# A change to a kernel

A Trainium2 kernel in raw Bass. Each change is traced through the code before it is run; then its result is given, and at the end why.

## The inputs

The reference program's inputs, by name, type and shape:

~~~text
x: float32 [2, 128, 64, 64]
L0_conv_qkv_w: float32 [2, 384, 128]
L0_conv_qkv_b: float32 [2, 384]
L0_conv_rpb: float32 [2, 4, 13, 13]
L0_conv_proj_w: float32 [2, 128, 128]
L0_conv_proj_b: float32 [2, 128]
L0_conv_ln_g: float32 [128]
L0_conv_ln_b: float32 [128]
L1_conv_w_qkv: float32 [384, 128]
L1_conv_w_kernel: float32 [36, 96]
L1_conv_b_kernel: float32 [36]
L1_conv_w_proj: float32 [128, 128]
L1_conv_alpha: float32 []
L1_conv_beta: float32 []
L2_attn_Wq: float32 [128, 128]
L2_attn_bq: float32 [128]
L2_attn_Wk: float32 [128, 128]
L2_attn_bk: float32 [128]
L2_attn_Wv: float32 [128, 128]
L2_attn_bv: float32 [128]
L2_ffn_sigma: float32 [16]
L2_ffn_phi: float32 [4096, 16]
L2_ffn_M_u: float32 [4, 3, 128, 128]
L2_ffn_M_phi_plus: float32 [4, 16, 128, 128]
L2_ffn_M_phi_minus: float32 [4, 16, 128, 128]
L2_ffn_log_weights: float32 [4]
L2_ffn_gumbel: float32 [4]
L3_attn_Wq: float32 [128, 128]
L3_attn_Wk: float32 [128, 128]
L3_attn_Wv: float32 [128, 128]
L3_ffn_router_w: float32 [128, 8]
L3_ffn_router_b: float32 [8]
L3_ffn_expert_w: float32 [8, 128, 128]
L3_ffn_expert_b: float32 [8, 128]
~~~

## The kernel

This version passes the check below. Parts that the changes do not touch are left out, as marked.

~~~python
from contextlib import ExitStack, contextmanager
import numpy as np
import concourse.bass as bass
from concourse import mybir
F32 = mybir.dt.float32
F32R = mybir.dt.float32r
ALU = mybir.AluOpType
ACT = mybir.ActivationFunctionType
AX = mybir.AxisListType
ds = bass.ds
B, C, H, W = 2, 128, 64, 64
L = H * W
N = B * L
CH = 512
NCH = L // CH
TPC = CH // 128
HEADS, HD = 4, 32
GN_GROUP = 4
KW = 7
QR, QC = 8, 16
RR, RC = QR + KW - 1, QC + KW - 1
NKEY = RR * RC
# ... lines 23 to 28 left out
NF = 16
R = 64
NB = L // R
SLOTS = NB
SPB = 8
MOE = 8
# ... lines 35 to 51 left out
def allocator(nc, ctx, tag):
    sb = lambda n, s, dtype=F32: ctx.enter_context(nc.sbuf_tensor(n + tag, s, dtype))
    pb = lambda n, s: ctx.enter_context(nc.psum_tensor(n + tag, s, F32))
# ... lines 55 to 60 left out
def load_and_group_norm(nc, T, first):
    X, Y = T["X"], T["Y"]
    with ExitStack() as ctx:
        sb, pb = allocator(nc, ctx, "_0" if first else "_1")
        stats = sb("gn_stats", [128, B, NCH, 6])
        mv = sb("gn_mv", [128, B, 2])
        mom = sb("gn_mom", [128, B, 2])
        grp = sb("gn_grp", [128, B, 2])
        var = sb("gn_var", [128, B])
        rstd = sb("gn_rstd", [128, B])
        ps = pb("gn_ps", [128, CH])
        S = Stage(nc, ctx, [("x_loaded", B * NCH // 2), "const_loaded", "stats_done", "aggr_done", "sq_done", "mom_done",
                            "grp_in_psum", "grp_done", "gvar_a", "gvar_b", "sd_done", "rstd_done"])
        with S.block() as block:
# ... lines 75 to 84 left out
            def _(e):
                if first:
                    loads = [(T["ident"], T["c_ident"]), (T["gmat"], T["c_gmat"]), (T["eps"], T["c_eps"])]
                    for dst, src in loads:
                        e.dma_start(dst[:, :], src).then_inc(S["const_loaded"], 16)
                    e.wait_ge(S["const_loaded"], 16 * len(loads))
                e.wait_ge(S["gvar_b"], 1)
                e.activation(var[:, :], var[:, :], ACT.Sqrt, bias=T["eps"][:, 0:1]).then_inc(S["sd_done"], 1)
# ... lines 93 to 100 left out
            def _(e):
                if first:
                    e.wait_ge(S["const_loaded"], 48)
                    rows = L // 128
# ... lines 105 to 109 left out
                for b in range(B):
                    for c in range(NCH):
                        if first and c % 2 == 0:
                            e.wait_ge(S["x_loaded"][(b * NCH + c) // 2], 16)
                        at = b * L + c * CH
                        e.bn_stats(stats[:, b, c, :], X[:, at:at + CH]).then_inc(S["stats_done"], 1)
# ... lines 116 to 119 left out
                e.tensor_tensor(mom[:, :, 1], mv[:, :, 0], mv[:, :, 0], ALU.mult).then_inc(S["sq_done"], 1)
                e.wait_ge(S["sq_done"], 1)
                e.tensor_tensor(mom[:, :, 1], mom[:, :, 1], mv[:, :, 1], ALU.add)
                e.tensor_copy(mom[:, :, 0], mv[:, :, 0]).then_inc(S["mom_done"], 1)
                e.wait_ge(S["grp_in_psum"], 1)
                e.tensor_copy(grp[:, :, :].rearrange("p b m -> p (b m)"), ps[:, 0:2 * B]).then_inc(S["grp_done"], 1)
                e.wait_ge(S["grp_done"], 1)
                e.tensor_tensor(var[:, :], grp[:, :, 0], grp[:, :, 0], ALU.mult).then_inc(S["gvar_a"], 1)
                e.wait_ge(S["gvar_a"], 1)
                e.tensor_tensor(var[:, :], grp[:, :, 1], var[:, :], ALU.subtract).then_inc(S["gvar_b"], 1)
# ... lines 130 to 135 left out
def neighbourhood_attention(nc, T):
    X, Y = T["X"], T["Y"]
    Yrows = Y[:, :].rearrange("p (r c) -> p r c", c=W)
    scale = -float(HD) ** -0.5
    QS = 4
    WIN = QS + KW - 1
    NK = WIN * WIN
    SUB, BANDS = W // QS, H // QS
    UNITS = SUB // 4
    PER = 2 * BANDS
    PASSES = [(layer, b) for layer in range(2) for b in range(B)]
    G = PER * len(PASSES)
    STEPS = 3 * NCH
    NQ, NS, NP, NV = 3, 3, 2, 4
    RUN = (WIN - 1) * RC + WIN
    PARTS = 4
    PROWS = H // PARTS
    start_of = lambda i: min(max(QS * i - KW // 2, 0), H - WIN)
    def place(g):
        n, t = divmod(g, PER)
        return n, t // 2, t % 2
    def step_slot(m):
        n, i = divmod(m, STEPS)
        return (n - 1) * PER + 4 + i
    with ExitStack() as ctx:
        sb, pb = allocator(nc, ctx, "_na")
        stats = sb("gn_stats", [128, B, NCH, 6])
        mv, mom, grp = (sb("gn_" + n, [128, B, 2]) for n in ("mv", "mom", "grp"))
# ... lines 164 to 174 stand in the diff
        v_out = [sb(f"na_vo{i}", [128, TPC, VW]) for i in range(2)]
        v_in = [sb(f"na_v{i}", [128, 2 * UNITS, VW]) for i in range(NV)]
        q_masked = [sb(f"na_qm{i}", [128, 2 * UNITS, HEADS, QS * QS]) for i in range(NQ)]
        s_sb = [sb(f"na_s{i}", [128, UNITS, NK]) for i in range(NS)]
        nmax = sb("na_nmax", [128, NS, UNITS])
        p_sb = [sb(f"na_p{i}", [128, UNITS, NK]) for i in range(NP)]
        pt_sb = [sb(f"na_pt{i}", [128, UNITS, 128]) for i in range(2)]
# ... lines 182 to 212 stand in the diff
                def group(n, part):
                    for i in range(2):
                        e.wait_ge(S["v_stored"][i], 16 * ((n * NCH + 2 * part) // 2 + 1))
                    rows = slice(part * PROWS, (part + 1) * PROWS)
                    V = T["v_dram"][n].rearrange("(r c) d -> r c d", c=W)[rows]
                    windows = T["v_windows"][n, rows]
                    for k in range(WIN):
                        first = QS - KW // 2 + k
                        e.dma_start(windows[:, k, 1:SUB - 1, :], V[:, first:first + QS * (SUB - 3) + 1:QS, :])\
                            .then_inc(S["v_grouped"][part], 16)
                    e.dma_start(windows[:, :, 0, :], V[:, 0:WIN, :]).then_inc(S["v_grouped"][part], 16)
                    e.dma_start(windows[:, :, SUB - 1, :], V[:, W - WIN:W, :]).then_inc(S["v_grouped"][part], 16)
                def load(g):
                    n, r, half = place(g)
                    k0 = start_of(r)
                    for part in range((k0 + WIN - 1) // PROWS + 1):
                        e.wait_ge(S["v_grouped"][part], 16 * (WIN + 2) * (n + 1))
                    if g >= NV:
                        e.wait_ge(S["o_in_psum"], g - NV + 1)
                    e.dma_start(v_in[g % NV][0:NK, :, :],
                                T["v_windows"][n, k0:k0 + WIN, :, half * 2 * UNITS:(half + 1) * 2 * UNITS, :]
                                .rearrange("r k s d -> (r k) s d")).then_inc(S["v_loaded"][g % NV], 16)
                for b in range(B):
# ... lines 236 to 258 stand in the diff
                                group(n, part)
            @block.tensor
            def _(e):
                def project_inputs(m):
                    n, i = divmod(m, STEPS)
                    u, k = divmod(i, 3)
                    layer, b = PASSES[n]
                    back = m - 4 if m < STEPS else m - 1
                    if back >= 0:
                        e.wait_ge(S[("k_out", "v_out", "q_out")[back % 3]], back // 3 + 1)
                    if n >= B and i == 0:
                        e.wait_ge(S["s_in_psum"], PER * (n - B + 1))
                    if n >= B and k == 0:
                        e.wait_ge(S["y_written"], (n - B) * BANDS + 2 * (u + 1))
                    if n < B and k == 0:
# ... lines 274 to 287 stand in the diff
                    e.wait_ge(S["q_masked"], g + 1)
                    e.wait_ge(S["k_out"], n * NCH + (k0 + WIN - 1) // 8 + 1)
                    if g >= 2:
                        e.wait_ge(S["s_biased"], g - 1)
                    for s in range(2 * UNITS):
                        c0, side = start_of(half * 2 * UNITS + s), s % 2 * 64
                        mm = e.matmul(psS[g % 2][side:side + 64, s // 2 * NK:(s // 2 + 1) * NK],
                                      q_masked[g % NQ][:, s, :, :].rearrange("p h q -> p (h q)"),
                                      Krows[PASSES[n][1]][:, k0:k0 + WIN, c0:c0 + WIN], start=True, stop=True)
                    mm.then_inc(S["s_in_psum"], 1)
# ... lines 298 to 304 left out
                def values(g):
                    e.wait_ge(S["pt_copied"], g + 1)
                    e.wait_ge(S["v_loaded"][g % NV], 16 * (g // NV + 1))
                    if g >= 1:
                        e.wait_ge(S["o_masked"], g)
                    for s in range(2 * UNITS):
                        u, side = s // 2, s % 2 * 64
                        mm = e.matmul(psO[side:side + 64, u // 2, u % 2 * 129:(u % 2 + 1) * 129],
                                      pt_sb[g % 2][0:NK, u, side:side + 64], v_in[g % NV][0:NK, s, 0:129],
# ... lines 314 to 359 stand in the diff
            def _(e):
                def keep(m):
                    n, i = divmod(m, STEPS)
                    u, k = divmod(i, 3)
                    layer, b = PASSES[n]
# ... lines 365 to 375 stand in the diff
                    e.wait_ge(S["v_out"], i + 1)
                    e.dma_start(T["v_dram"][n, u * CH:(u + 1) * CH, :].rearrange("(j p) c -> p j c", p=128),
                                v_out[i % 2][:, :, :]).then_inc(S["v_stored"][i % 2], 16)
                def exponentials(g):
                    e.wait_ge(S["s_shifted"], g + 1)
                    if g >= NP:
                        e.wait_ge(S["pt_in_psum"], g - NP + 1)
                    e.activation(p_sb[g % NP][:, :, :], s_sb[g % NS][:, :, :], ACT.Exp, scale=-1.0).then_inc(S["p_done"], 1)
                def copy_turned(g):
                    e.wait_ge(S["pt_in_psum"], g + 1)
                    if g >= 2:
# ... lines 387 to 410 stand in the diff
                e.wait_ge(S["w_loaded"], 16 * WLOADS)
                e.wait_ge(S["bq_done"], 1)
                for m in range(STEPS):
# ... lines 414 to 431 stand in the diff
                    n, i = divmod(m, STEPS)
                    u, k = divmod(i, 3)
                    if k != 1:
                        return
                    at = n * NCH + u
                    e.wait_ge(S["v_in_psum"], at + 1)
                    if at >= 2:
                        e.wait_ge(S["v_stored"][at % 2], 16 * (at // 2))
                    e.tensor_tensor(v_out[at % 2][:, :, 0:128], bank_of(m)[:, :].rearrange("p (j c) -> p j c", j=TPC),
# ... lines 441 to 456 stand in the diff
                    n, r, half = place(g)
                    kind = 0 if r == 0 else 2 if r == BANDS - 1 else 1
                    e.wait_ge(S["s_in_psum"], g + 1)
                    if g >= NS:
                        e.wait_ge(S["p_done"], g - NS + 1)
                    e.tensor_tensor(s_sb[g % NS][:, :, :].rearrange("p u k -> p (u k)"), psS[g % 2][:, 0:UNITS * NK],
                                    table[PASSES[n][0]][:, kind, half:half + UNITS, :].rearrange("p u k -> p (u k)"), ALU.add)\
# ... lines 464 to 466 left out
                def take_values(g):
                    e.wait_ge(S["o_in_psum"], g + 1)
                    e.reciprocal(rinv[:, g % 2, :].rearrange("p (a b) -> p a b", a=2),
                                 psO[:, :, 0:258].rearrange("p a (b c) -> p a b c", b=2)[:, :, :, 128]).then_inc(S["rinv_done"], 1)
                    if g >= 2:
                        e.wait_ge(S["f_in_psum"], g - 1)
                    e.tensor_tensor(o_own[g % 2][:, :, :].rearrange("p (a b) c -> p a b c", a=2),
                                    psO[:, :, 0:258].rearrange("p a (b c) -> p a b c", b=2)[:, :, :, 0:128],
                                    own_head[:, :].unsqueeze(1).unsqueeze(1).to_broadcast([128, 2, 2, 128]), ALU.mult)\
                        .then_inc(S["o_masked"], 1)
                    e.wait_ge(S["rinv_done"], g + 1)
# ... lines 478 to 484 stand in the diff
                e.memset(T["mean_row"][:, 127:128], 1.0 / C)
                e.tensor_scalar(T["centre"][:, :], T["ident"][:, :], 1.0 / C, None, ALU.subtract)
                e.tensor_tensor(T["pick_row"][:, :], T["ident"][:, 0:rows], T["ident"][:, rows:2 * rows], ALU.add)
                parts = T["ident"][:, :].rearrange("p (s h q) -> p s h q", s=2, h=HEADS)
                e.tensor_reduce(fold[:, :].rearrange("p (s q) -> p s q", s=2), parts.rearrange("p s h q -> p s q h"),
                                AX.X, ALU.add).then_inc(S["fold_done"], 1)
                e.tensor_reduce(row_head[:, :], parts.rearrange("p s h q -> p h s q"), AX.XY, ALU.add)\
                    .then_inc(S["row_head_done"], 1)
                e.wait_ge(S["row_head_done"], 1)
                e.tensor_copy(own_head[:, :].rearrange("p (h d) -> p h d", h=HEADS),
                              row_head[:, :].unsqueeze(2).to_broadcast([128, HEADS, HD])).then_inc(S["fold_done"], 1)
                for i in range(2):
                    op = e.memset(v_out[i][:, :, 128:VW], 1.0)
                for b in range(B):
                    for c in range(NCH):
                        if c % 2 == 0:
                            e.wait_ge(S["x_loaded"][(b * NCH + c) // 2], 16)
                        at = b * L + c * CH
                        e.bn_stats(stats[:, b, c, :], X[:, at:at + CH]).then_inc(S["stats_done"], 1)
                e.wait_ge(S["stats_done"], B * NCH)
                for b in range(B):
                    e.bn_aggr(mv[:, b, :], stats[:, b, :, :].rearrange("p c s -> p (c s)")).then_inc(S["aggr_done"], 1)
                e.wait_ge(S["aggr_done"], B)
                e.tensor_tensor(mom[:, :, 1], mv[:, :, 0], mv[:, :, 0], ALU.mult).then_inc(S["sq_done"], 1)
                e.wait_ge(S["sq_done"], 1)
# ... lines 510 to 516 stand in the diff
                e.tensor_tensor(var[:, :], grp[:, :, 1], var[:, :], ALU.subtract).then_inc(S["gvar_b"], 1)
                e.wait_ge(S["sd_done"], 1)
                e.reciprocal(rstd[:, :], var[:, :]).then_inc(S["rstd_done"], 1)
                e.wait_ge(S["rstd_done"], 1)
                for c in range(NCH // 2):
                    at = slice(c * 1024, (c + 1) * 1024)
# ... lines 523 to 531 stand in the diff
                for g in range(G + 2):
                    if g >= 2:
                        take_values(g - 2)
                    if g + 2 < G:
                        add_bias(g + 2)
# ... lines 537 to 544 stand in the diff
                    n, r, half = place(g)
# ... lines 546 to 560 stand in the diff
                    at = slice(L + c * 1024, L + (c + 1) * 1024)
                    e.tensor_scalar(Y[:, at], X[:, at], grp[:, 1, 0:1], rstd[:, 1:2], ALU.subtract, ALU.mult)\
                        .then_inc(S["normed"][1], 1)
                def shift(g):
                    e.wait_ge(S["s_max"], g + 1)
                    e.tensor_tensor(s_sb[g % NS][:, :, :], s_sb[g % NS][:, :, :],
                                    nmax[:, g % NS, :].unsqueeze(2).to_broadcast([128, UNITS, NK]), ALU.subtract)\
# ... lines 568 to 574 left out
def layer_norm_channels(nc, T, src, dst, tag, affine=None):
    X, NT = T["X"], L // 128
# ... lines 577 to 579 left out
    with ExitStack() as ctx:
        sb, pb = allocator(nc, ctx, "_" + tag)
# ... lines 582 to 584 left out
        rows = [sb(f"ln_rows{b}", [128, 128], F32R) for b in range(B)]
# ... lines 586 to 589 left out
        S = Stage(nc, ctx, ["c_in_psum", "squared", "centred", "v_summed", "sd_done", "rstd_done", "rows_high",
                            "rows_done", "r_in_psum", "scaled", "z_done"])
        with S.block() as block:
            @block.tensor
            def _(e):
# ... lines 595 to 600 left out
                def variance(c):
                    b, u = divmod(c, NCH)
                    e.wait_ge(S["squared"], c + 1)
                    for j in range(TPC):
                        t = u * TPC + j
                        mm = e.matmul(psV[b][:, :], T["mean_row"][:, 127 - t:255 - t], sq[c % 3][:, j * 128:(j + 1) * 128],
                                      start=(t == 0), stop=(t == NT - 1))
                    mm.then_inc(S["v_summed"], 1)
                def spread(c):
# ... lines 610 to 613 left out
                    for j in range(TPC):
                        t = u * TPC + j
                        mm = e.matmul(psR[c % 3][:, j * 128:(j + 1) * 128],
                                      T["pick_row"][:, t:t + 1].to_broadcast([128, 128]), rows[b][:, :],
                                      start=True, stop=True)
                    mm.then_inc(S["r_in_psum"], 1)
# ... lines 620 to 665 left out
def norm_into_residual(nc, T):
    with ExitStack() as ctx:
        sb, _ = allocator(nc, ctx, "_l0")
        gain, bias = sb("ln_g", [128, 1]), sb("ln_b", [128, 1])
        S = Stage(nc, ctx, ["ln_loaded"])
# ... lines 671 to 677 left out
def conv_attention(nc, T):
    X, Y = T["X"], T["Y"]
    KH = K2 * HEADS
# ... lines 681 to 684 left out
    with ExitStack() as ctx:
        sb, pb = allocator(nc, ctx, "_c3")
# ... lines 687 to 696 left out
        with ExitStack() as inner:
# ... lines 698 to 701 left out
            ps = [[pbi(f"c3_ps{p}{i}", [128, CH]) for i in range(3)] for p in "kv"]
# ... lines 703 to 705 left out
            with P.block() as block:
                @block.sync
                def _(e):
                    e.dma_start(wqkv[:, :, :], T["c3_wqkv"]).then_inc(P["qkv_loaded"], 16)
                    loads = [(wker[:, :, :], T["c3_wker"]),
# ... lines 711 to 719 left out
                def _(e):
# ... lines 721 to 730 left out
                    for c in range(NC2):
                        keys_values(c)
                        if c == 3:
                            e.wait_ge(P["w_turned_copied"], 1)
                            e.wait_ge(P["beta_done"], 1)
                            for p in range(3):
                                mm = e.matmul(ps_eff[:, :], w_turned[:, p, :], wker[:, p, :], start=(p == 0), stop=(p == 2))
# ... lines 738 to 763 left out
                    e.tensor_scalar(alpha_ident[:, :], T["ident"][:, :], alpha[:, 0:1], None, ALU.mult)
# ... lines 765 to 770 left out
                        e.tensor_copy(compact[:, i * 3 * HEADS:(i + 1) * 3 * HEADS], T["ident"][:, 32 * i:32 * i + 3 * HEADS])
# ... lines 772 to 782 left out
        psL, psLt, psW, psP, psQ = (pb(n, [128, CH]) for n in ("c3_psL", "c3_psLt", "c3_psW", "c3_psP", "c3_psQ"))
        psB = [pb(f"c3_psB{i}", [128, CH]) for i in range(3)]
# ... lines 785 to 790 left out
        S = Stage(nc, ctx, ["q_in_psum3", "q_copied3", "prod_p", "prod_d", "scored", "l_copied", "lt_in_psum", "max_done",
                            "sub_done", "exp_done", "sum_done", "ri_done", "attn_done", "w_in_psum", "w_high", "w_split",
                            "spread", "m_done", "acc_done", "proj_in_psum3", "x_added"])
        steps = range(-2, NC2)
        inside = lambda c: 0 <= c < NC2
        NQ = len(parts)
        with S.block() as block:
            @block.tensor
            def _(e):
# ... lines 800 to 803 left out
                def score(c, i):
# ... lines 805 to 808 left out
                    for j in range(3):
                        k = 3 * j + i
                        buf = prod_pool[pool_count(c, k) % NPP] if k in pool_k else prod_dve[dve_count(c, k) % NPD]
                        mm = e.matmul(psL[32 * j:32 * (j + 1), :], hsum[:, i, :], buf[:, :], start=(i == 0), stop=(i == 2))
# ... lines 813 to 838 left out
                def project(c, h):
                    e.wait_ge(S["acc_done"], summed(c, parts[h][-1]))
                    if c >= 1 and h == 0:
                        e.wait_ge(S["x_added"], c)
                    e.matmul(psP[:, :], wproj[:, :], acc[h][:, :], start=(h == 0), stop=(h == NQ - 1)).then_inc(S["proj_in_psum3"], 1)
# ... lines 844 to 983 left out
def linear_attention(nc, T):
    X, Y = T["X"], T["Y"]
    with ExitStack() as ctx:
        sb, pb = allocator(nc, ctx, "_la")
        w, bias = sb("la_w", [128, 3, 128]), sb("la_b", [128, 3])
# ... lines 989 to 1002 left out
        S = Stage(nc, ctx, ["k_in_psum_l", "v_in_psum_l", "k_copied", "kv_done", "kv_summed", "bqkv_done",
                            "q_in_psum_l", "q_scaled", "q_added"])
# ... lines 1005 to 1055 left out
        sb, _ = allocator(nc, ctx, "_mix")
# ... lines 1057 to 1059 left out
        raw = [sb(f"mx_raw{i}", [128, 4, NF // 2 * 128]) for i in range(2)]
        raw_u = sb("mx_rawu", [128, 4, 3 * 128])
        mixed = [sb(f"mx_mixed{i}", [128, NF // 2, 128]) for i in range(2)]
        S = Stage(nc, ctx, ["small_loaded", ("mat_loaded", 4), "mu_loaded", "chain", "sig_done", "acc_step",
                            "high_done", "split_done"])
# ... lines 1065 to 1151 left out
def spectral_inputs(nc, T, G):
    PC = 2048
    with ExitStack() as ctx:
        sb, pb = allocator(nc, ctx, "_fwd")
# ... lines 1156 to 1160 left out
        ps = [pb(f"fw_ps{i}", [128, CH]) for i in range(4)]
        NP = B * 128 * R // PC
        S = Stage(nc, ctx, ["u_stored", ("u_loaded", 4), "fwd_loaded", "phi_loaded", "f_in_psum", "f_copied",
                            ("piece_stored", NP), "filt_stored"])
# ... lines 1165 to 1222 left out
                    e.tensor_copy(dst, src).then_inc(S["f_copied"], 1)
def spectral_slots(nc, T, G):
    NE = 4 * 4
    NPV = 6
    AHEAD = 2
    with ExitStack() as ctx:
        sb, pb = allocator(nc, ctx, "_slot")
# ... lines 1230 to 1238 left out
        S = Stage(nc, ctx, [("slot_loaded", SPB + AHEAD), "u_high", "u_split", "f_high", "f_split", "f_used", "v_high", "v_split",
                            "v_in_psum_s", "y_minus", "y_sum", ("y_stored", SPB)])
        signs = G["sign"][:, 0:1]
        def load(e, u, slot):
            uh = T["u_hat"].rearrange("(g i) (b d s) -> g i b d s", i=2, b=B, s=R)
            for b in range(B):
                src = uh[ds(slot, 1), :, b, :, :].rearrange("g i d s -> d (g i) s")
                e.dma_start(u_raw[u % AHEAD][:, b, :, :], src).then_inc(S["slot_loaded"][u], 16)
            for part in range(2):
                row = T["filt_hat"][ds(slot * 2 + part, 1), :, :, :]
                src = bass.AP(row.tensor, row.offset, [[1, R], [2 * R, NF * 2], [1, R]])
                e.dma_start(f_raw[u % AHEAD][part * R:(part + 1) * R, :, :, :].rearrange("p k o r -> p (k o) r"), src)\
                    .then_inc(S["slot_loaded"][u], 16)
# ... lines 1252 to 1354 left out
def spectral_inverse(nc, T):
    PC, NP = 2048, 8
    with ExitStack() as ctx:
        sb, pb = allocator(nc, ctx, "_inv")
# ... lines 1359 to 1361 left out
        ps = [pb(f"iv_ps{i}", [128, CH]) for i in range(4)]
        S = Stage(nc, ctx, ["inv_loaded", ("yh_loaded", NP), "i_in_psum", "i_act", "i_dve", ("o_stored", NP)])
# ... lines 1364 to 1404 left out
def autoregressive(nc, T, G):
    X = T["X"]
    with ExitStack() as ctx:
        _, pb = allocator(nc, ctx, "_ar")
        ps = [pb(f"ar_ps{i}", [128, CH]) for i in range(2)]
        S = Stage(nc, ctx, ["ar_in_psum", "ar_added"])
# ... lines 1411 to 1429 left out
def spectral_output(nc, T, G):
    X = T["X"]
    with ExitStack() as ctx:
        sb, pb = allocator(nc, ctx, "_so")
        o_in = [sb(f"so_o{i}", [128, TPC, 128]) for i in range(NCH)]
        ps = [pb(f"so_ps{i}", [128, CH]) for i in range(2)]
        S = Stage(nc, ctx, [("seq_loaded", NCH), "so_in_psum", "so_added"])
# ... lines 1437 to 1462 left out
def spectral_bank(nc, T):
    with ExitStack() as ctx:
        sb, _ = allocator(nc, ctx, "_sp")
        G = {"sign": sb("sp_sign", [128, 1]), "keep": sb("sp_keep", [128, NCH])}
        for part in "hl":
# ... lines 1468 to 1480 left out
def causal_attention(nc, T):
    X, Y = T["X"], T["Y"]
    NT = L // 128
    scale = float(C) ** -0.5
    with ExitStack() as ctx:
        sb, pb = allocator(nc, ctx, "_ca")
# ... lines 1487 to 1502 left out
        o_sb = [sb(f"ca_o{i}", [128, 128]) for i in range(2)]
        ps = [pb(f"ca_ps{i}", [128, CH]) for i in range(8)]
        psS, psT, psO, psX = ps[0:3], ps[3:5], ps[5:7], ps[7]
# ... lines 1506 to 1509 left out
        S = Stage(nc, ctx, ["s_in_psum_c", "s_copied", "nmax_done", "p_done_c", "pt_in_psum_c", "pt_act", "pt_dve", "pv_piece",
                            "pv_done", "ri_done_c", "o_scaled_c", "ox_in_psum", "x_added_c"])
# ... lines 1512 to 1671 left out
def experts(nc, T):
    X, Y = T["X"], T["Y"]
# ... lines 1674 to 1678 left out
        sb, pb = allocator(nc, ctx, "_ex")
# ... lines 1680 to 1690 left out
        psL, psT = pb("ex_psL", [128, CH]), pb("ex_psT", [128, CH])
        psG = [pb(f"ex_psG{i}", [128, CH]) for i in range(NG)]
        psO = [pb(f"ex_psO{i}", [128, CH]) for i in range(2)]
# ... lines 1694 to 1708 left out
                e.tensor_tensor(pick[:, :], T["ident"][:, 0:MOE], T["ident"][:, MOE:2 * MOE], ALU.add)
# ... lines 1710 to 1715 left out
        S = Stage(nc, ctx, ["l_in_psum_e", "l_taken", "gate_chain", "lg_shifted", "exp_done_e", "g_ready", "gt_in_psum",
                            "gt_copied", "g_spread", "z_gated", "e_summed", "out_done", ("out_stored", NC2)])
# ... lines 1718 to 1857 left out
def build_program(nc, T):
# ... lines 1859 to 1866 left out
    with ExitStack() as ctx:
        sb = lambda n, s: ctx.enter_context(nc.sbuf_tensor(n, s, F32))
        X = T["X"] = sb("X", [128, N])
        T["ident"], T["gmat"], T["eps"] = sb("ident", [128, 128]), sb("gmat", [128, 128]), sb("eps", [128, 1])
# ... lines 1871 to 1873 left out
        with nc.sbuf_tensor("Y", [128, N], F32) as Y:
# ... lines 1875 to 1882 left out
        with nc.sbuf_tensor("Y2", [128, N], F32) as Y:
# ... lines 1884 to 1891 left out
    at = np.zeros((9, 128, NKEY), np.int64)
# ... lines 1893 to 1900 left out
        inside = (k >= start) & (k < start + KW)
        return np.clip(k - q + KW - 1, 0, 2 * KW - 2), inside
    for rk in range(3):
        ri, rin = axis(QR, RR, row_rel[rk], rk, H)
        for ck in range(3):
# ... lines 1906 to 1914 left out
    at, mask = _window_tables()
# ... lines 1916 to 1933 left out
    both = np.zeros((B, B, NB, 2 * SLOTS))
    for b in range(B):
        both[b, b] = fwd.reshape(NB, 2 * SLOTS)
# ... lines 1937 to 1960 left out
    c, at = _constants()
# ... lines 1962 to 1972 left out
    wk = f("L1_conv_w_kernel").reshape(HEADS, K2, 3 * C // HEADS)
    col = np.zeros((3 * C, 128), np.float32)
# ... lines 1975 to 1978 left out
    bk = np.zeros((128, 1), np.float32)
# ... lines 1980 to 1988 left out
    rows = np.zeros((128, NF, 2 * R), np.float32)
    for blk in range(NB):
        rows[blk] = phi[:, blk * R + 1:blk * R + 1 + 2 * R]
# ... lines 1992 to 2009 left out
    T = {n[3:]: nc.dram_tensor(n, v.shape, _mybir.dt.from_np(v.dtype), kind="ExternalInput").ap()
         for n, v in arrays.items()}
# ... lines 2012 to 2015 left out
~~~

## The check

Each version is built for the chip and then run in the instruction-level simulator with its race detector on. The run must end, and the outputs must be finite and agree with the reference within bounds. A version can fail by a data race, a semaphore race, a deadlock, NaN or inf, wrong values, a read of memory that it has not written, or a refusal by the build. The simulator fills memory that was never written with NaN and refuses most reads of bytes that still belong to an earlier tile. The race detector takes semaphore waits and drains, with what follows from them, as order. Queue order serves between TensorE's matmuls and transposes, except in the row-tile case below; on another engine it does not order a compute instruction's write after an earlier compute instruction's read, whatever the distance. It also counts as data races, when nothing orders them, two engines on one PSUM bank and 32-partition quadrant, reads included; two matmuls from different row tiles of one tiling mode into one bank and quadrant; and two Pool instructions in which different Q7 cores both read or both write the same 16 partitions, the cores being counted from each operand's start partition. A wait on an engine's compute instruction covers its earlier compute instructions. Most reads of SBUF or PSUM bytes last written under another tensor's name are refused, padding included.

## Change 1, to the kernel above

~~~diff
--- before.py
+++ after.py
@@ -164,11 +164,14 @@
         var, rstd = sb("gn_var", [128, B]), sb("gn_rstd", [128, B])
         K_img = [sb(f"na_K{b}", [128, L]) for b in range(B)]
         Krows = [K[:, :].rearrange("p (r c) -> p r c", c=W) for K in K_img]
-        raw_bias = [sb(f"na_rawbias{layer}", [128, 3, 2, WIN * RC]) for layer in range(2)]
-        raw_mask = sb("na_rawmask", [128, 3, 2, WIN * RC])
+        raw_bias, raw_mask = sb("na_rawbias", [128, 3, HEADS * NKEY]), sb("na_rawmask", [128, 3, NKEY])
+        pick_all = sb("na_pickall", [128, 128])
+        pick_head = [sb(f"na_pick{layer}", [128, 11 * 16]) for layer in range(2)]
         table = [sb(f"na_table{layer}", [128, 3, UNITS + 1, NK]) for layer in range(2)]
-        wq, wk, wv, wp = ([sb(f"na_w{k}{layer}", [128, 128]) for layer in range(2)] for k in "qkvp")
-        bq, bk, bp = ([sb(f"na_b{k}{layer}", [128, 1]) for layer in range(2)] for k in "qkp")
+        weights = [sb(f"na_w{layer}", [128, 4, 128]) for layer in range(2)]
+        wq, wk, wv, wp = ([weights[layer][:, i, :] for layer in range(2)] for i in range(4))
+        biases = sb("na_b", [128, 2, 4])
+        bq, bk, bp = ([biases[:, layer, i:i + 1] for layer in range(2)] for i in (0, 1, 3))
         bv = [sb(f"na_bv{layer}", [128, 128]) for layer in range(2)]
         headmask, row_head = sb("na_headmask", [128, HEADS]), sb("na_rowhead", [128, HEADS])
         own_head, fold = sb("na_own", [128, 128]), sb("na_fold", [128, 32])
@@ -182,31 +185,31 @@
         rinv = sb("na_rinv", [128, 2, UNITS])
         folds = [sb(f"na_folds{i}", [128, UNITS, 32]) for i in range(2)]
         o_own = [sb(f"na_oo{i}", [128, UNITS, 128]) for i in range(2)]
+        o_rows = sb("na_or", [128, 128])
         o_sb = [sb(f"na_o{i}", [128, 256]) for i in range(2)]
         psS = [pb(f"na_psS{i}", [128, CH]) for i in range(2)]
         psT, psKV = pb("na_psT", [128, CH]), pb("na_psKV", [128, CH])
         psO = pb("na_psO", [128, 2, CH])
-        psF = [pb(f"na_psF{i}", [128, CH]) for i in range(2)]
-        bank_of = lambda m: (psKV, psT, psF[0], psF[1])[m % 4] if m < STEPS else psKV
+        psA, psP = pb("na_psA", [128, CH]), pb("na_psP", [128, CH])
+        bank_of = lambda m: (psKV, psT, psA, psP)[m % 4] if m < STEPS else psKV
+        psB = lambda rk: psO[:, 0, :] if rk == 2 else psS[rk][:, :]
         S = Stage(nc, ctx, [("x_loaded", B * NCH // 2), "const_loaded", "stats_done", "aggr_done", "sq_done", "mom_done",
                             "grp_in_psum", "grp_done", "gvar_a", "gvar_b", "sd_done", "rstd_done", ("normed", B),
-                            "w_loaded", "mask_loaded", ("bias_loaded", 2), "row_head_done", "fold_done", "bq_done", "tables_done",
+                            "w_loaded", "mask_loaded", ("bias_loaded", 2), "pick_zero", "pick_done", "row_head_done", "fold_done",
+                            "bq_done", "table_in_psum", "tables_done",
                             "k_in_psum", "v_in_psum", "q_in_psum", "k_out", "v_out", "q_out", ("v_stored", 2),
                             ("v_grouped", PARTS), ("v_loaded", NV), "q_masked", "s_in_psum", "s_biased", "s_max", "s_shifted", "p_done",
                             "pt_in_psum", "pt_copied", "o_in_psum", "rinv_done", "fold_scaled", "o_masked", "f_in_psum",
-                            "f_copied", "proj_in_psum", "y_written"])
-        WLOADS, RLOADS = 17, 48
-        def raw_loads(dst, src):
-            for rk in range(3):
-                for s in range(2):
-                    for inner in range(2):
-                        ck = 1 if inner else 2 * s
-                        dr, dc = QR - QS if rk == 2 else 0, QC - QS if ck == 2 else 0
-                        at = dr * RC + dc
-                        for h in range(HEADS):
-                            row = s * 64 + h * 16
-                            yield (dst[row:row + 16, rk, inner, 0:RUN],
-                                   src(3 * rk + ck, h).rearrange("(r c) k -> r c k", c=QC)[dr:dr + QS, dc:dc + QS, at:at + RUN])
+                            "f_copied", "ot_in_psum", "ot_copied", "proj_in_psum", "y_written"])
+        WLOADS = 6
+        def raw_loads(dst, src, first):
+            for kind in range(9):
+                rk, ck = divmod(kind, 3)
+                dr, dc = QR - QS if rk == 2 else 0, QC - QS if ck == 2 else 0
+                rows, at = src(kind), dr * RC + dc
+                n = rows.shape[1] - at
+                yield (dst[32 * rk + first:32 * rk + first + 16, ck, 0:n],
+                       rows.rearrange("(r c) k -> r c k", c=QC)[dr:dr + QS, dc:dc + QS, at:at + n])
         with S.block() as block:
             @block.sync
             def _(e):
@@ -236,23 +239,22 @@
                     for c in range(NCH // 2):
                         e.dma_start(X[:, b * L + c * 1024:b * L + (c + 1) * 1024],
                                     T["x"][b, :, c * 1024:(c + 1) * 1024]).then_inc(S["x_loaded"][b * NCH // 2 + c], 16)
-                loads = [(w[layer][:, :], T["na_w"][layer, i, :, :]) for layer in range(2) for i, w in enumerate((wq, wk, wv, wp))]
-                loads += [(x[layer][:, :], T["na_b"][layer, i, :].unsqueeze(1)) for layer in range(2) for i, x in ((0, bq), (1, bk), (3, bp))]
+                loads = [(weights[0][:, :, :], T["na_w"][0].rearrange("k p c -> p k c")),
+                         (headmask[:, :], T["c_hsum"][:, 0, 0:HEADS])]
                 loads += [(bv[layer][:, :], T["na_b"][layer, 2, :].partition_broadcast(128)) for layer in range(2)]
-                loads += [(headmask[:, :], T["c_hsum"][:, 0, 0:HEADS])]
+                loads += [(weights[1][:, :, :], T["na_w"][1].rearrange("k p c -> p k c"))]
+                e.dma_start(biases[:, :, :].rearrange("p l k -> p (l k)"), T["na_b"].rearrange("l k c -> c (l k)"),
+                            allow_slow_non_contiguous=True).then_inc(S["w_loaded"], 16)
                 for dst, src in loads:
                     e.dma_start(dst, src).then_inc(S["w_loaded"], 16)
-                for dst, src in raw_loads(raw_bias[0], lambda kind, h: T["na_bias"][0, kind, :, h, :]):
-                    e.dma_start(dst, src).then_inc(S["bias_loaded"][0], 16)
-                for part in range(PARTS):
-                    group(0, part)
-                    if part == 0:
-                        for g in range(NV):
-                            load(g)
-                for dst, src in raw_loads(raw_bias[1], lambda kind, h: T["na_bias"][1, kind, :, h, :]):
-                    e.dma_start(dst, src).then_inc(S["bias_loaded"][1], 16)
+                group(0, 0)
+                for g in range(NV):
+                    load(g)
+                group(0, 1)
                 for g in range(NV, G):
                     load(g)
+                    if g in (NV + 1, NV + 5):
+                        group(0, 2 + g // (NV + 5))
                     for n in range(1, len(PASSES)):
                         for part in range(PARTS):
                             if step_slot(n * STEPS + 6 * part + 5) + 4 == g:
@@ -274,14 +276,14 @@
                         e.wait_ge(S["normed"][b], u // 2 + 1)
                     ps, y = bank_of(m), Y[:, b * L + u * CH:b * L + (u + 1) * CH]
                     if k == 0:
-                        e.matmul(ps[:, :], wk[layer][:, :], y, start=True, stop=True).then_inc(S["k_in_psum"], 1)
+                        e.matmul(ps[:, :], wk[layer], y, start=True, stop=True).then_inc(S["k_in_psum"], 1)
                     if k == 1:
                         for j in range(TPC):
-                            mm = e.matmul(ps[:, j * 128:(j + 1) * 128], y[:, j * 128:(j + 1) * 128], wv[layer][:, :],
+                            mm = e.matmul(ps[:, j * 128:(j + 1) * 128], y[:, j * 128:(j + 1) * 128], wv[layer],
                                           start=True, stop=True)
                         mm.then_inc(S["v_in_psum"], 1)
                     if k == 2:
-                        e.matmul(ps[:, :], wq[layer][:, :], y, start=True, stop=True).then_inc(S["q_in_psum"], 1)
+                        e.matmul(ps[:, :], wq[layer], y, start=True, stop=True).then_inc(S["q_in_psum"], 1)
                 def scores(g):
                     n, r, half = place(g)
                     k0 = start_of(r)
@@ -314,46 +316,73 @@
                                       start=True, stop=True)
                     mm.then_inc(S["o_in_psum"], 1)
                 def fold_heads(g):
-                    j, half = divmod(g, 2)
                     e.wait_ge(S["fold_scaled"], g + 1)
                     e.wait_ge(S["o_masked"], g + 1)
-                    if j >= 2 and half == 0:
-                        e.wait_ge(S["y_written"], j - 1)
+                    if g >= 1:
+                        e.wait_ge(S["ot_copied"], g)
                     for u in range(UNITS):
-                        at = half * 128 + u * 32
-                        mm = e.matmul(psF[j % 2][:, at:at + 32], o_own[g % 2][:, u, :], folds[g % 2][:, u, :],
+                        mm = e.matmul(psA[32 * u:32 * u + 32, 0:128], folds[g % 2][:, u, :], o_own[g % 2][:, u, :],
                                       start=True, stop=True)
                     mm.then_inc(S["f_in_psum"], 1)
+                def turn_output(g):
+                    e.wait_ge(S["f_copied"], g + 1)
+                    e.transpose(psA[:, 128:256], o_rows[:, :], T["ident"][:, :]).then_inc(S["ot_in_psum"], 1)
                 def project(j):
-                    e.wait_ge(S["f_copied"], j + 1)
-                    layer = PASSES[j // BANDS][0]
-                    e.matmul(psF[j % 2][:, 256:512], wp[layer][:, :], o_sb[j % 2][:, :], start=True, stop=True)\
+                    e.wait_ge(S["ot_copied"], 2 * (j + 1))
+                    if j >= 1:
+                        e.wait_ge(S["y_written"], j)
+                    layer, at = PASSES[j // BANDS][0], j % 2 * 256
+                    e.matmul(psP[:, at:at + 256], wp[layer], o_sb[j % 2][:, :], start=True, stop=True)\
                         .then_inc(S["proj_in_psum"], 1)
+                def tables(layer):
+                    e.wait_ge(S["bias_loaded"][layer], 16 * 9)
+                    keys = lambda raw, at: raw[:, at:at + WIN * RC].rearrange("p (r c) -> p r c", c=RC)[:, :, 0:WIN]
+                    if layer == 1:
+                        e.wait_ge(S["tables_done"], 1)
+                    for ck in range(3):
+                        for h in range(HEADS):
+                            for rk in range(3):
+                                rows = slice(32 * rk, 32 * rk + 16 * (layer + 1))
+                                e.matmul(psB(rk)[:, ck * NK:(ck + 1) * NK], pick_head[layer][rows, (3 - h) * 16:(11 - h) * 16],
+                                         keys(raw_bias[rows, ck, :], h * NKEY), start=(h == 0), stop=False)
+                        for rk in range(3):
+                            rows = slice(32 * rk, 32 * rk + 16)
+                            mm = e.matmul(psB(rk)[:, ck * NK:(ck + 1) * NK],
+                                          pick_all[rows, :],
+                                          keys(raw_mask[rows, ck, :], 0), start=False, stop=True)
+                    mm.then_inc(S["table_in_psum"], 1)
                 e.wait_ge(S["const_loaded"], 48)
+                e.wait_ge(S["mask_loaded"], 16 * 9)
+                e.wait_ge(S["pick_done"], 1)
+                tables(0)
                 e.wait_ge(S["mom_done"], 1)
-                e.matmul(psS[0][:, 0:2 * B], T["gmat"][:, :], mom[:, :, :].rearrange("p b m -> p (b m)"),
+                e.matmul(psO[:, 1, 0:2 * B], T["gmat"][:, :], mom[:, :, :].rearrange("p b m -> p (b m)"),
                          start=True, stop=True).then_inc(S["grp_in_psum"], 1)
                 e.wait_ge(S["w_loaded"], 16 * WLOADS)
                 for m in range(STEPS):
                     project_inputs(m)
-                e.wait_ge(S["grp_done"], 1)
+                    if m == STEPS // 2:
+                        tables(1)
+                e.wait_ge(S["tables_done"], 2)
                 scores(0)
                 scores(1)
                 for name in ("k_out", "v_out", "q_out"):
                     e.wait_ge(S[name], NCH)
                 m = STEPS
-                for g in range(G + 3):
+                for g in range(G + 5):
                     if g + 2 < G:
                         scores(g + 2)
+                    if 0 <= g - 3 < G:
+                        turn_output(g - 3)
                     if g < G:
                         transposes(g)
                     if m < STEPS * len(PASSES) and step_slot(m) == g:
                         project_inputs(m)
                         m += 1
+                    if g >= 5 and g % 2 == 1:
+                        project((g - 5) // 2)
                     if 0 <= g - 2 < G:
                         fold_heads(g - 2)
-                    if g >= 4 and g % 2 == 0:
-                        project((g - 4) // 2)
                     if 0 <= g - 1 < G:
                         values(g - 1)
             @block.scalar
@@ -365,11 +394,15 @@
                     if k == 0:
                         e.wait_ge(S["k_in_psum"], n * NCH + u + 1)
                         e.activation(K_img[b][:, u * CH:(u + 1) * CH], bank_of(m)[:, :], ACT.Identity,
-                                     bias=bk[layer][:, 0:1]).then_inc(S["k_out"], 1)
+                                     bias=bk[layer]).then_inc(S["k_out"], 1)
                     if k == 2:
                         e.wait_ge(S["q_in_psum"], n * NCH + u + 1)
-                        e.activation(Y[:, b * L + u * CH:b * L + (u + 1) * CH], bank_of(m)[:, :], ACT.Identity,
-                                     bias=bq[layer][:, 0:1], scale=scale).then_inc(S["q_out"], 1)
+                        for band in range(2):
+                            at = b * L + u * CH + band * 256
+                            op = e.activation(Y[:, at:at + 256].rearrange("p (s r c) -> p r s c", r=QS, c=QS),
+                                              bank_of(m)[:, band * 256:(band + 1) * 256].rearrange("p (r s c) -> p r s c", r=QS, c=QS),
+                                              ACT.Identity, bias=bq[layer], scale=scale)
+                        op.then_inc(S["q_out"], 1)
                         store(n, u)
                 def store(n, u):
                     i = n * NCH + u
@@ -387,24 +420,33 @@
                         e.wait_ge(S["o_in_psum"], g - 1)
                     e.activation(pt_sb[g % 2][0:NK, :, :].rearrange("p u q -> p (u q)"), psT[0:NK, :], ACT.Copy)\
                         .then_inc(S["pt_copied"], 1)
-                def copy_folded(j):
-                    e.wait_ge(S["f_in_psum"], 2 * (j + 1))
-                    if j >= 2:
+                def copy_folded(g):
+                    e.wait_ge(S["f_in_psum"], g + 1)
+                    if g >= 1:
+                        e.wait_ge(S["ot_in_psum"], g)
+                    e.activation(o_rows[:, :], psA[:, 0:128], ACT.Copy).then_inc(S["f_copied"], 1)
+                def copy_output(g):
+                    j, half = divmod(g, 2)
+                    e.wait_ge(S["ot_in_psum"], g + 1)
+                    if j >= 2 and half == 0:
                         e.wait_ge(S["proj_in_psum"], j - 1)
-                    e.activation(o_sb[j % 2][:, :], psF[j % 2][:, 0:256], ACT.Copy).then_inc(S["f_copied"], 1)
+                    e.activation(o_sb[j % 2][:, half * 128:(half + 1) * 128], psA[:, 128:256], ACT.Copy).then_inc(S["ot_copied"], 1)
                 def write(j):
                     n, r = divmod(j, BANDS)
                     layer, b = PASSES[n]
                     e.wait_ge(S["proj_in_psum"], j + 1)
                     e.wait_ge(S["q_masked"], 2 * (j + 1))
                     rows = Yrows[:, b * H + r * QS:b * H + (r + 1) * QS, :].rearrange("p r (s c) -> p s r c", c=QS)
-                    e.activation(rows, psF[j % 2][:, 256:512].rearrange("p (s r c) -> p s r c", r=QS, c=QS), ACT.Identity,
-                                 bias=bp[layer][:, 0:1]).then_inc(S["y_written"], 1)
+                    e.activation(rows, psP[:, j % 2 * 256:j % 2 * 256 + 256].rearrange("p (s r c) -> p s r c", r=QS, c=QS), ACT.Identity,
+                                 bias=bp[layer]).then_inc(S["y_written"], 1)
                 loads = [(T["ident"], T["c_ident"]), (T["gmat"], T["c_gmat"]), (T["eps"], T["c_eps"])]
                 for dst, src in loads:
                     e.dma_start(dst[:, :], src).then_inc(S["const_loaded"], 16)
-                for dst, src in raw_loads(raw_mask, lambda kind, h: T["c_namask"][:, kind, :]):
+                for dst, src in raw_loads(raw_mask, lambda kind: T["c_namask"][:, kind, :], 0):
                     e.dma_start(dst, src).then_inc(S["mask_loaded"], 16)
+                for layer in range(2):
+                    for dst, src in raw_loads(raw_bias, lambda kind: T["na_bias"][layer, kind].rearrange("q h k -> q (h k)"), 16 * layer):
+                        e.dma_start(dst, src).then_inc(S["bias_loaded"][layer], 16)
                 e.wait_ge(S["const_loaded"], 48)
                 e.wait_ge(S["gvar_b"], 1)
                 e.activation(var[:, :], var[:, :], ACT.Sqrt, bias=T["eps"][:, 0:1]).then_inc(S["sd_done"], 1)
@@ -414,18 +456,20 @@
                     keep(m)
                 exponentials(0)
                 m = STEPS
-                for g in range(G + 4):
+                for g in range(G + 5):
+                    if 0 <= g - 3 < G:
+                        copy_folded(g - 3)
                     if g + 1 < G:
                         exponentials(g + 1)
+                    if 0 <= g - 3 < G:
+                        copy_output(g - 3)
                     if g < G:
                         copy_turned(g)
                     if m < STEPS * len(PASSES) and step_slot(m) == g:
                         keep(m)
                         m += 1
-                    if g >= 3 and g % 2 == 1 and (g - 3) // 2 < G // 2:
-                        copy_folded((g - 3) // 2)
-                    if g >= 4 and g % 2 == 0:
-                        write((g - 4) // 2)
+                    if g >= 5 and g % 2 == 1:
+                        write((g - 5) // 2)
             @block.vector
             def _(e):
                 def keep_values(m):
@@ -441,16 +485,14 @@
                                     bv[PASSES[n][0]][:, :].unsqueeze(1).to_broadcast([128, TPC, 128]), ALU.add)\
                         .then_inc(S["v_out"], 1)
                 def make_table(layer):
-                    e.wait_ge(S["mask_loaded"], 16 * RLOADS)
-                    e.wait_ge(S["bias_loaded"][layer], 16 * RLOADS)
-                    inside = lambda raw, rows, inner: raw[rows, :, inner, :].rearrange("p k (r c) -> p k r c", c=RC)[:, :, :, 0:WIN]
-                    for side in range(2):
-                        rows = slice(64 * side, 64 * side + 64)
-                        for slot in range(UNITS + 1):
-                            inner = slot != side * UNITS
-                            op = e.tensor_tensor(table[layer][rows, :, slot, :].rearrange("p k (r c) -> p k r c", c=WIN),
-                                                 inside(raw_mask, rows, inner), inside(raw_bias[layer], rows, inner),
-                                                 ALU.subtract)
+                    e.wait_ge(S["table_in_psum"], layer + 1)
+                    for rk in range(3):
+                        for side in range(2):
+                            rows, edge = slice(64 * side, 64 * side + 64), side * UNITS
+                            inner = slice(0, UNITS) if side else slice(1, UNITS + 1)
+                            e.tensor_copy(table[layer][rows, rk, edge, :], psB(rk)[rows, 2 * side * NK:(2 * side + 1) * NK])
+                            op = e.tensor_copy(table[layer][rows, rk, inner, :],
+                                               psB(rk)[rows, NK:2 * NK].unsqueeze(1).to_broadcast([64, UNITS, NK]))
                     op.then_inc(S["tables_done"], 1)
                     e.wait_ge(S["tables_done"], layer + 1)
                 def add_bias(g):
@@ -478,7 +520,21 @@
                     e.tensor_tensor(folds[g % 2][:, :, :], fold[:, :].unsqueeze(1).to_broadcast([128, UNITS, 32]),
                                     rinv[:, g % 2, :].unsqueeze(2).to_broadcast([128, UNITS, 32]), ALU.mult)\
                         .then_inc(S["fold_scaled"], 1)
+                for layer in range(2):
+                    op = e.memset(pick_head[layer][:, :], 0.0)
+                op.then_inc(S["pick_zero"], 1)
                 e.wait_ge(S["const_loaded"], 48)
+                e.wait_ge(S["pick_zero"], 1)
+                for layer in range(2):
+                    for rk in range(3):
+                        one = T["ident"][32 * rk:32 * rk + 32, 32 * rk + 16 * layer:32 * rk + 16 * layer + 16]
+                        for at in (3, 7):
+                            op = e.tensor_scalar(pick_head[layer][32 * rk:32 * rk + 32, at * 16:(at + 1) * 16], one, -1.0, None, ALU.mult)
+                for rk in range(3):
+                    one = T["ident"][32 * rk:32 * rk + 16, 32 * rk:32 * rk + 16]
+                    op = e.tensor_copy(pick_all[32 * rk:32 * rk + 16, :].rearrange("p (n q) -> p n q", n=8),
+                                       one.unsqueeze(1).to_broadcast([16, 8, 16]))
+                op.then_inc(S["pick_done"], 1)
                 rows = L // 128
                 e.memset(T["mean_row"][:, 0:127], 0.0)
                 e.memset(T["mean_row"][:, 128:255], 0.0)
@@ -510,7 +566,7 @@
                 e.tensor_tensor(mom[:, :, 1], mom[:, :, 1], mv[:, :, 1], ALU.add)
                 e.tensor_copy(mom[:, :, 0], mv[:, :, 0]).then_inc(S["mom_done"], 1)
                 e.wait_ge(S["grp_in_psum"], 1)
-                e.tensor_copy(grp[:, :, :].rearrange("p b m -> p (b m)"), psS[0][:, 0:2 * B]).then_inc(S["grp_done"], 1)
+                e.tensor_copy(grp[:, :, :].rearrange("p b m -> p (b m)"), psO[:, 1, 0:2 * B]).then_inc(S["grp_done"], 1)
                 e.wait_ge(S["grp_done"], 1)
                 e.tensor_tensor(var[:, :], grp[:, :, 0], grp[:, :, 0], ALU.mult).then_inc(S["gvar_a"], 1)
                 e.wait_ge(S["gvar_a"], 1)
@@ -523,9 +579,10 @@
                     e.tensor_scalar(Y[:, at], X[:, at], grp[:, 0, 0:1], rstd[:, 0:1], ALU.subtract, ALU.mult)\
                         .then_inc(S["normed"][0], 1)
                 e.wait_ge(S["w_loaded"], 16 * WLOADS)
+                make_table(0)
                 for m in range(STEPS):
                     keep_values(m)
-                make_table(0)
+                make_table(1)
                 add_bias(0)
                 add_bias(1)
                 m = STEPS
@@ -537,8 +594,6 @@
                     if m < STEPS * len(PASSES) and step_slot(m) == g:
                         keep_values(m)
                         m += 1
-                    if g == PER:
-                        make_table(1)
             @block.gpsimd
             def _(e):
                 def mask_queries(g):
@@ -546,15 +601,14 @@
                     e.wait_ge(S["q_out"], n * NCH + r // 2 + 1)
                     if g >= NQ:
                         e.wait_ge(S["s_in_psum"], g - NQ + 1)
-                    row, col = PASSES[n][1] * H + r * QS, half * 2 * UNITS * QS
-                    q = Yrows[:, row:row + QS, col:col + 2 * UNITS * QS].rearrange("p r (s c) -> p s r c", c=QS)
-                    for h in range(HEADS):
-                        op = e.tensor_scalar(q_masked[g % NQ][:, :, h, :].rearrange("p s (r c) -> p s r c", c=QS), q,
-                                             headmask[:, h:h + 1], None, ALU.mult)
-                    op.then_inc(S["q_masked"], 1)
+                    at, all_heads = PASSES[n][1] * L + r * 256 + half * 128, [128, 2 * UNITS, HEADS, QS * QS]
+                    q = Y[:, at:at + 128].rearrange("p (s q) -> p s q", s=2 * UNITS)
+                    e.tensor_tensor(q_masked[g % NQ][:, :, :, :], q.unsqueeze(2).to_broadcast(all_heads),
+                                    headmask[:, :].unsqueeze(1).unsqueeze(3).to_broadcast(all_heads), ALU.mult)\
+                        .then_inc(S["q_masked"], 1)
                 e.wait_ge(S["w_loaded"], 16 * WLOADS)
                 for layer in range(2):
-                    op = e.tensor_scalar(bq[layer][:, :], bq[layer][:, :], scale, None, ALU.mult)
+                    op = e.tensor_scalar(bq[layer], bq[layer], scale, None, ALU.mult)
                 op.then_inc(S["bq_done"], 1)
                 e.wait_ge(S["rstd_done"], 1)
                 for c in range(NCH // 2):
~~~

### Trace

1. Hunks in order.
 - Allocations: `raw_bias` is one [128,3,1232] buffer for both layers, `raw_mask` is [128,3,308], and `pick_all` and `pick_head` are new. The weights and small biases are packed. `o_rows` is new, and `psA`/`psP` replace `psF`.
 - Semaphores `pick_zero`, `pick_done`, `table_in_psum`, `ot_in_psum` and `ot_copied` are new. WLOADS is 6 and `raw_loads` yields 9 pieces.
 - Sync queue: packed loads, and `group(0, 2..3)` moved among the loads.
 - TensorE: `tables`, swapped fold operands, `turn_output`, and `project` into `psP`.
 - ScalarE: q stored as (s r c), `copy_folded`, `copy_output`, and the bias and mask DMAs.
 - VectorE: `make_table` copies from PSUM, and pick matrices are built.
 - GpSimd: one `tensor_tensor` in `mask_queries`.

2. Space. PSUM: psS 2, psT, psKV, psO 2, psA, psP = 8 banks. SBUF: the raw buffers go from 15840 to 14784+3696 bytes, plus picks 512+1408 and `o_rows` 512, so growth is about 5 KiB. X, Y and K_img take 96 KiB, and the remaining visible buffers about 85 KiB with VW near 130. That is some 25 KiB below the limit of about 208 KiB.

3. Are unwritten raw elements read? The worst piece has dr=4, dc=12, at=100. Bias n = 1232-100 = 1132. The h=3 view begins at 924 and its last element is 924+9*22+9 = 1131, inside. Mask n = 208 and the last read is 207, inside. Each head keeps its stride of 308 after the shift. The slice 924:1144 also stays inside 1232.

4. Partitions of the table operands. Layer 0 reads rows 32rk..+16. Layer 1 reads 32rk..+32, so the layer 0 bias rows meet `pick_head[1]` rows that must be zero. `one` for layer 1 is ident columns 32rk+16..+32, zero in the first 16 rows. Layer 0 bias is finite and was waited for by `tables(0)`. Slice `(3-h)*16:(11-h)*16` moves blocks 3 and 7 to h and 4+h, giving partitions s*64+h*16+q, as the old row formula did. The sign is -bias+mask, as before. `pick_all` is read only in the 16 rows written.

5. Ordering of the pick build. The memsets end with `pick_zero`, VectorE waits for it, then overwrites, and the last copy increments `pick_done`. TensorE waits for `pick_done`, 48 on `const_loaded`, 16*9 on the mask and 16*9 per bias layer. The ScalarE queue issues exactly 9 of each, before any compute wait. This closes.

6. Do row tiles collide in PSUM? rk 0, 1 and 2 use rows 0, 32 and 64, and write psS[0], psS[1] and psO bank 0 respectively, so each bank keeps one row tile. Accumulation runs h=0 with start, h=1..3, then mask; the groups for ck 0, 1, 2 are one after another within a bank. The Trainium skill's PSUM page says `first_mm` clears the bits of the bank and not its data, so finished columns 0..99 survive the start at 100.

7. Table handoff. `table_in_psum` is on the last matmul and VectorE waits layer+1. `tables(1)` follows m=12 and waits `tables_done` 1. VectorE reaches `make_table(0)` before any `keep_values`, so the wait is met. `scores(0)` waits `tables_done` 2, which covers both the psS reads and the earlier group-norm copy from psO bank 1. The removed `grp_done` wait is thus replaced. `values(0)` comes later on TensorE and is covered too. Group-norm uses psO bank 1 while the tables use bank 0.

8. Table contents. Side 0 puts ck 0 in slot 0 and ck 1 in 1..4; side 1 puts ck 2 in slot 4 and ck 1 in 0..3. This matches the old `inner = slot != side * UNITS`. A 64-partition PSUM read starting at 0 or 64, with one PSUM input, is legal.

9. Weights and biases. One biases DMA plus five in `loads` gives 6 = WLOADS. The bias columns are 0, 1, 3 as before. GpSimd scales only column 0 of each layer; ScalarE reads bq after `bq_done`. The strided bias load has 1024 four-byte runs, far under the HWDGE per-engine limit in the Trainium skill's DMA page. It needs the builder to accept `allow_slow_non_contiguous`, which no printed line contradicts.

10. Query layout. For u, bands at u*512 and u*512+256 are written as (s r c), with 16 subwindows of 16. GpSimd reads b*L+r*256+half*128, eight subwindows of 16, and u=r//2 matches `q_out`. Broadcasts are [128,8,4,16] for both inputs, all SBUF. `write(j)` overwrites the same 256 columns, after `q_masked` 2(j+1). The y reads of k=0,1,2 finish before the q write through `q_in_psum`.

11. Sync order. Start rows 4r-3 give: g=4,5 need part 0; g=6 needs rows to 18, part 1; g=14 needs row 34, part 2; g=22 needs row 50, part 3. `group(0,1)` is before load 4; group 2 follows load 5 and group 3 follows load 9 (2+9//9=3). Pass 1 groups begin after load 13, and part 3 of pass 1 at 31, after load 22 first met the first total. No total is filled by the wrong group.

12. psA hazard: does TensorE write it while ScalarE reads? fold(k) waits `ot_copied` k. `copy_folded(k)` waits `f_in_psum` k+1 and `ot_in_psum` k. turn(k) waits `f_copied` k+1, `copy_output(k)` waits `ot_in_psum` k+1, and then fold(k+1) may run. The cycle is strictly serial, so both the bank and `o_rows` are safe. Fold outputs fill partitions 0, 32, 64 and 96, so all 128 rows exist before the copy. The result is [token, channel], transposed to [channel, token], in the old half*128+u*32 order.

13. psP and o_sb. `project(j)` waits `y_written` j, so `write(j-1)` has left the bank although the column half alternates. `copy_output` for j=2, half 0, waits `proj_in_psum` 1, freeing o_sb[0]. The setup uses of psA and psP end with the waits for NCH on `k_out`, `v_out`, `q_out`.

14. Can the new serial chain deadlock? At g=5 TensorE does scores(7), turn(2), transposes(5), project_inputs(25), project(0), fold(3), values(4). ScalarE does copy_folded(2), exp(6), copy_output(2), copy_turned(5), write(0). turn(2) needs copy_folded(2), which needs fold(2) from g=4. project(0) needs output copies 0 and 1, done at g=4. fold(3) needs copy_output(2), behind exp(6), whose scores were issued at g=4 and whose PSUM release is transposes(4). take_values(3) precedes it through values(3) at g=4. At g=36 the pass 2 projection needs `y_written` 2, written at g=7. At g=89, u=7 of pass 3 needs 32, written at g=67. The GpSimd loop is left out; nothing printed makes its `shift` depend on the later fold.

15. Last trips. G=128 and both loops run to 132. Last fold at g=129, turn and copies at 130, project(63) and write(63) at 131. At the start, g=3 is the first turn with `copy_folded(0)`. The counts match.

16. No fault appears. The riskiest access is psA, shared by fold, transpose and ScalarE reads; `e.wait_ge(S["ot_copied"], g)` in `fold_heads` and the `f_copied` wait in `turn_output` close it. Residual risk lies in builder acceptance of the strided load and in the unseen GpSimd loop. The forecast is that the version passes.

Verdict before the run: it passes the check (chance of passing: 86 in 100).

### Result

The version passed the check. It also gave the right result on a Trainium2 chip.

## Why change 1 passed

A near version failed with a data race:

~~~text
PsumBankConflict: PSUM bank conflict (core 0): Activation READ(na_psP_na) and the earlier PE WRITE(na_psP_na) both use PSUM bank 7, partitions 0-31, and nothing orders them: the earlier instruction is PE instruction #3548 and engine Activation is only synchronized with PE instructions through #3547.
Prior Instruction I-6233 :  PE Matmult wait:S[y_written]>=63 out=[dt.float32@na_psP_na_set+256:[[512, 128], [1, 256]]] in=[dt.float32@na_o1_na_set:[[256, 128], [1, 256]], dt.float32@na_w1_na_set+384:[[512, 128], [1, 128]]] start_tensor_calc=True stop_tensor_calc=True tile_size=(128, 128) tile_position=(0, 0)  update:S[proj_in_psum]++1
[cut]
~~~

From that version to this one:

~~~diff
--- before.py
+++ after.py
@@ -386,5 +386,4 @@
                     if 0 <= g - 1 < G:
                         values(g - 1)
-                project(G // 2 - 1)
             @block.scalar
             def _(e):
@@ -472,5 +471,4 @@
                     if g >= 5 and g % 2 == 1:
                         write((g - 5) // 2)
-                write(G // 2 - 1)
             @block.vector
             def _(e):
~~~

The last trips were the easy place to break. The loops run `range(G + 5)` with G = 128. At g = 131, `if g >= 5 and g % 2 == 1` already gives `project(63)` and `write(63)`, so every j from 0 to 63 occurs once on each queue.

The near version kept `project(G // 2 - 1)` and `write(G // 2 - 1)` after the loops, repeating j = 63. The repeated matmul, PE #3548, waits only for `y_written` 63, which covers the reads up to `write(62)`. `write(63)` waits for `proj_in_psum` 64, met by #3547. So #3548 may rewrite bank 7 while ScalarE reads it. The message names PE #3548 and an Activation read, but not which `write(63)`.

In this version `project(j)` waits `y_written` j, so `write(j-1)` has left `psP` first, although the column halves alternate. `write(j)` waits `proj_in_psum` j+1, and no later matmul enters `psP` unguarded. The deciding rule is in the message and in the Trainium skill's PSUM page: two engines on one bank and quadrant need order, whatever the columns.

The trace in hindsight. The forecast was right. Step 13 with step 15 decided it: the `y_written` j wait, and "project(63) and write(63) at 131", which recounts correctly (131 - 5 = 126, half is 63) and is where the near version added its repeat. No step's conclusion is false, but step 14 misnames one wait: transposes(4), through `pt_in_psum` 5, frees the SBUF buffer `p_sb[0]` for exp(6), so it is not a PSUM release. Step 2's total rested on an assumed `VW`, step 9 on builder acceptance of the strided load, and step 14 on left-out GpSimd lines. The pass settles those for the build and simulator, and the chip run gave the right result too.

To carry over. When a software-pipelined loop's trip count or stage offset changes, evaluate its last trips and check that no trailing call repeats an index: with a single bank such as `psP`, the PSUM reuse wait for index j frees the bank only from the reader of j-1.
